# A change to a kernel

A Trainium2 kernel in Tile for eight cores. Each change is traced through the code before it is run; then its result is given, and at the end why.

## The inputs

From the reference program:

~~~python
kernel_name = 'mk_xattn_ffn_d2_seqx_r4_e722a4'
~~~

The reference program's inputs, by name, type and shape, before any split over the cores:

~~~text
x: bfloat16 [4, 512, 512]
ctx_1024: bfloat16 [4, 512, 256]
fside_BxSx2_0: bfloat16 [4, 512, 2]
L0_xattn_Wq: bfloat16 [128, 256]
L0_xattn_bq: bfloat16 [128]
L0_xattn_Wk: bfloat16 [128, 256]
L0_xattn_bk: bfloat16 [128]
L0_ffn_router_weight: bfloat16 [512]
L0_ffn_router_bias: bfloat16 [1]
L0_ffn_w1: bfloat16 [512, 2048]
L0_ffn_b1: bfloat16 [2048]
L0_ffn_w2: bfloat16 [2048, 512]
L0_ffn_b2: bfloat16 [512]
L1_xattn_Wq: bfloat16 [512, 512]
L1_xattn_Wkv: bfloat16 [256, 1024]
L1_xattn_Wout: bfloat16 [512, 512]
L1_xattn_bout: bfloat16 [512]
L1_ffn_weight: bfloat16 [512, 512]
L1_ffn_bias: bfloat16 [512]
~~~

## The kernel

This version passes the check below.

~~~python
import numpy as np
import concourse.bass as bass
from concourse import mybir
from concourse.libnrt import PhysicalAddress, get_dma_mask_from_physical, logical_to_physical_core_id
A = mybir.AluOpType
F = mybir.ActivationFunctionType
AX = mybir.AxisListType
BF = mybir.dt.bfloat16
F32 = mybir.dt.float32
EPS = 1e-5
MAGIC = 12582912.0
GUARD = 0.97 * (60.0 * 4.0) ** 2
def input_shard_spec():
    return {
        "x": (("core_a", "core_b"), "hbm", None),
        "ctx_1024": (("core_a", "core_b"), None, None),
        "fside_BxSx2_0": (("core_a", "core_b"), None, None),
    }
def route_to_rank0(arm, rank):
    base = arm.logical - arm.logical % 8
    dst = logical_to_physical_core_id(base, arm.node_id_4, trn_type="TRN2")
    src = logical_to_physical_core_id(base + rank, arm.node_id_4, trn_type="TRN2")
    return PhysicalAddress.from_phys(dst, node_id=arm.node_id_4), get_dma_mask_from_physical(src, dst)
def kernel(tc, ins, outs):
    nc = tc.nc
    out = outs[0]
    x_in = ins["x"][0]
    ctx_in = ins["ctx_1024"][0]
    pos_in = ins["fside_BxSx2_0"][0]
    bf_np = mybir.dt.np(BF)
    ident_np = np.eye(128, dtype=np.float32).astype(bf_np)
    freqs = 10000.0 ** (-np.arange(4, dtype=np.float64) / 4.0) / (2.0 * np.pi)
    f8 = np.repeat(freqs, 2)
    sgn = np.tile(np.array([-1.0, 1.0]), 4)
    cst = np.zeros((128, 36), np.float32)
    cst[:, 0:16] = np.tile(f8 * sgn, 2)[None]
    cst[:, 16:32] = np.tile(f8, 2)[None]
    for i in range(4):
        cst[:, 32 + i] = (np.arange(128) // 16) % 4 == i
    ident_d = nc.inline_tensor(ident_np, name="ident_c")
    cst_d = nc.inline_tensor(cst, name="cst_c")
    pid = nc.vector.partition_id()
    ENG = mybir.EngineType
    with (
        tc.sbuf_pool(name="sb", bufs=1) as sb,
        tc.sbuf_pool(name="wk", bufs=2) as wk,
        tc.sbuf_pool(name="pt", bufs=3) as ptp,
        tc.psum_pool(name="lg", bufs=2) as lgp,
        tc.psum_pool(name="mm", bufs=3) as mmp,
        tc.psum_pool(name="avp", bufs=1) as avp,
    ):
        def mm_ps(dt=F32):
            return mmp.tile([128, 512] if dt == F32 else [128, 1024], dt, name="mm")
        def lg_ps():
            return lgp.tile([128, 1024], F32, name="lg")
        def vcopy(d, s):
            nc.vector.tensor_copy(d, s)
        def acopy(d, s):
            nc.scalar.copy(d, s)
        cstt = sb.tile([128, 36], F32, name="cstt")
        pos = sb.tile([128, 4, 2], BF, name="pos")
        ident = sb.tile([128, 128], BF, name="ident")
        ctx_sb = sb.tile([128, 4, 256], BF, name="ctx_sb")
        wqk = sb.tile([128, 2, 256], BF, name="wqk")
        bqk = sb.tile([128, 2], BF, name="bqk")
        x_sb = sb.tile([128, 2, 512], BF, name="x_sb")
        wkv = sb.tile([128, 2, 1024], BF, name="wkv")
        w1 = sb.tile([128, 4, 2048], BF, name="w1")
        b1r = sb.tile([16, 128], BF, name="b1r")
        bc = sb.tile([128, 4, 512], BF, name="bc")
        rb = sb.tile([128, 1], BF, name="rb")
        w2 = sb.tile([128, 16, 512], BF, name="w2")
        wq1 = sb.tile([128, 4, 512], BF, name="wq1")
        wl = sb.tile([128, 4, 512], BF, name="wl")
        wout = sb.tile([128, 4, 512], BF, name="wout")
        every = [sb.tile([128, 2, 8, 256], BF, name=f"every{t}") for t in range(2)]
        mine = [sb.tile([128, 512], BF, name=f"mine{t}") for t in range(2)]
        ov = out.rearrange("b (h t p) d -> p t (b h) d", h=2, t=2)
        with (tc.collective(replica_groups=[list(range(8))], shared_outs=[every[0][:], every[1][:]], sems=4) as cc,
              tc.manual_schedule(engines={ENG.PE, ENG.Activation, ENG.SP, ENG.DVE, ENG.Pool})):
            nc.sync.dma_start(out=ctx_sb[:], in_=ctx_in.rearrange("(k p) c -> p k c", p=128))
            nc.scalar.dma_start(out=ident[:], in_=ident_d[:, :])
            nc.scalar.dma_start(out=wqk[:, 1, :], in_=ins["L0_xattn_Wk"][:, :])
            nc.sync.dma_start(out=wqk[:, 0, :], in_=ins["L0_xattn_Wq"][:, :])
            nc.scalar.dma_start(out=pos[:], in_=pos_in.rearrange("(k p) c -> p k c", p=128))
            nc.scalar.dma_start(out=cstt[:], in_=cst_d[:, :])
            nc.scalar.preload_act_table(F.Exp)
            nc.gpsimd.dma_start(out=bqk[:, 1:2], in_=ins["L0_xattn_bk"][:].unsqueeze(1))
            nc.gpsimd.dma_start(out=bqk[:, 0:1], in_=ins["L0_xattn_bq"][:].unsqueeze(1))
            nc.sync.dma_start(out=wkv[:, :, 512:1024], in_=ins["L1_xattn_Wkv"].rearrange("(k p) c -> p k c", p=128)[:, :, 512:1024])
            nc.sync.dma_start(out=x_sb[:], in_=x_in.rearrange("(t p) d -> p t d", p=128))
            nc.sync.dma_start(out=wkv[:, :, 0:512], in_=ins["L1_xattn_Wkv"].rearrange("(k p) c -> p k c", p=128)[:, :, 0:512])
            nc.gpsimd.dma_start(out=b1r[:], in_=ins["L0_ffn_b1"].rearrange("(j p) -> j p", p=128))
            nc.gpsimd.dma_start(out=rb[:], in_=ins["L0_ffn_router_bias"][:].partition_broadcast(128))
            nc.gpsimd.dma_start(out=bc[:, 3, :], in_=ins["L0_ffn_router_weight"][:].partition_broadcast(128))
            for k in range(4):
                nc.sync.dma_start(out=w1[:, k, :], in_=ins["L0_ffn_w1"][k * 128:(k + 1) * 128, :])
            nc.sync.dma_start(out=bc[:, 0, :], in_=ins["L0_ffn_b2"][:].partition_broadcast(128))
            for k in range(4):
                nc.sync.dma_start(out=w2[:, 4 * k:4 * k + 4, :], in_=ins["L0_ffn_w2"][k * 512:(k + 1) * 512, :].rearrange("(k p) c -> p k c", p=128))
            nc.sync.dma_start(out=wq1[:], in_=ins["L1_xattn_Wq"].rearrange("(k p) c -> p k c", p=128))
            nc.sync.dma_start(out=bc[:, 1, :], in_=ins["L1_xattn_bout"][:].partition_broadcast(128))
            nc.sync.dma_start(out=wl[:], in_=ins["L1_ffn_weight"].rearrange("(k p) c -> p k c", p=128))
            nc.sync.dma_start(out=wout[:], in_=ins["L1_xattn_Wout"].rearrange("(k p) c -> p k c", p=128))
            nc.sync.dma_start(out=bc[:, 2, :], in_=ins["L1_ffn_bias"][:].partition_broadcast(128))
            neghalf = sb.tile([128, 1], F32, name="neghalf")
            nc.vector.memset(neghalf[:], -0.5)
            ones_f = sb.tile([128, 128], F32, name="ones_f")
            nc.vector.memset(ones_f[:], 1.0 / (512.0 * 512.0))
            vp = sb.tile([128, 4, 32, 18], BF, name="vp")
            nc.gpsimd.memset(vp[:, :, :, 16:18], 1.0)
            def transpose_to(ps, srcs, o=0):
                for i, s in enumerate(srcs):
                    nc.tensor.transpose(ps[:, o + i * 128:o + (i + 1) * 128], s, ident[:])
            def ln_st(pieces, tag):
                n = len(pieces)
                st = wk.tile([128, n, 6], F32, name="st_" + tag)
                for i, s in enumerate(pieces):
                    nc.vector.bn_stats(st[:, i, :], s)
                return st, tag
            def ln_ag(st, tag):
                mv = wk.tile([128, 2], F32, name="mv_" + tag)
                rs = wk.tile([128, 1], F32, name="rs_" + tag)
                nm = wk.tile([128, 1], F32, name="nm_" + tag)
                nc.vector.bn_aggr(mv[:], st[:])
                nc.vector.tensor_scalar_add(mv[:, 1:2], mv[:, 1:2], EPS)
                nc.gpsimd.tensor_tensor(rs[:], mv[:, 1:2], neghalf[:], op=A.pow)
                return mv, rs, nm
            def ln_s(pieces, tag):
                return ln_ag(*ln_st(pieces, tag))
            def ln_f(mv, rs, nm):
                nc.vector.tensor_scalar(nm[:], mv[:, 0:1], rs[:], -1.0, op0=A.mult, op1=A.mult)
                return rs, nm
            def ln_a(pieces, tag):
                return ln_f(*ln_s(pieces, tag))
            def ln_h(src, rs, nm, h, act=True):
                nc.vector.tensor_scalar(h[:, 0:256], src[:, 0:256], rs[:], nm[:], op0=A.mult, op1=A.add)
                if act:
                    nc.scalar.activation(h[:, 256:512], src[:, 256:512], F.Identity, bias=nm[:], scale=rs[:])
                else:
                    nc.vector.tensor_scalar(h[:, 256:512], src[:, 256:512], rs[:], nm[:], op0=A.mult, op1=A.add)
            def ln_t(h, hT, act=True):
                hTf = hT.rearrange("p a b -> p (a b)")
                if not act:
                    ps = mm_ps(BF)
                    transpose_to(ps, [h[:, i * 128:(i + 1) * 128] for i in range(4)])
                    vcopy(hTf, ps[:, 0:512])
                    return
                for o in range(2):
                    ps = mm_ps(BF)
                    transpose_to(ps, [h[:, (2 * o + i) * 128:(2 * o + i + 1) * 128] for i in range(2)])
                    (acopy if o else vcopy)(hTf[:, 256 * o:256 * o + 256], ps[:, 0:256])
            def ln_b(src, rs, nm, h, hT, act=True):
                ln_h(src, rs, nm, h, act)
                ln_t(h, hT, act)
            ctxT = sb.tile([128, 2, 512], BF, name="ctxT")
            wqkT = sb.tile([128, 4, 128], BF, name="wqkT")
            for j in range(2):
                ps = mm_ps(BF)
                transpose_to(ps, [ctx_sb[:, k, j * 128:(j + 1) * 128] for k in range(4)])
                (vcopy if j == 0 else acopy)(ctxT[:, j, :], ps[:, 0:512])
            wps = mm_ps(BF)
            transpose_to(wps, [wqk[:, 1, j * 128:(j + 1) * 128] for j in range(2)])
            vcopy(wqkT[:, 2:4, :].rearrange("p a b -> p (a b)"), wps[:, 0:256])
            posf = sb.tile([128, 4, 2], F32, name="posf")
            ang = sb.tile([128, 4, 2, 16], F32, name="ang")
            kk = sb.tile([128, 4, 2, 16], F32, name="kk")
            sc = sb.tile([128, 4, 2, 16], BF, name="sc")
            scq = sb.tile([128, 2, 2, 16], BF, name="scq")
            bqkf = sb.tile([128, 2], F32, name="bqkf")
            nc.vector.tensor_copy(bqkf[:], bqk[:])
            h0 = sb.tile([128, 2, 512], BF, name="h0")
            h0T = sb.tile([128, 2, 4, 128], BF, name="h0T")
            qkT = sb.tile([128, 2, 512], BF, name="qkT")
            for i in (1, 0):
                ps = mm_ps()
                for j in range(2):
                    nc.tensor.matmul(ps[:], lhsT=wqkT[:, 2 * i + j, :], rhs=ctxT[:, j, :], start=j == 0, stop=j == 1)
                if i == 1:
                    nc.vector.tensor_scalar(qkT[:, i, :], ps[:], bqkf[:, i:i + 1], None, op0=A.add)
                    wps = mm_ps(BF)
                    transpose_to(wps, [wqk[:, 0, j * 128:(j + 1) * 128] for j in range(2)])
                    acopy(wqkT[:, 0:2, :].rearrange("p a b -> p (a b)"), wps[:, 0:256])
                else:
                    nc.scalar.activation(qkT[:, i, :], ps[:], F.Identity, bias=bqkf[:, i:i + 1])
            kraw = sb.tile([128, 4, 512], BF, name="kraw")
            kro = sb.tile([128, 4, 512], BF, name="kro")
            ksw = sb.tile([128, 4, 512], BF, name="ksw")
            kr = sb.tile([128, 4, 512], BF, name="kr")
            def kv_mm(ps, k, v):
                for j in range(2):
                    nc.tensor.matmul(ps, lhsT=ctxT[:, j, k * 128:(k + 1) * 128], rhs=wkv[:, j, 512 * v:512 * v + 512], start=j == 0, stop=j == 1)
            def v_ev(ps, k, eng):
                (vcopy if eng else acopy)(vp[:, k, :, 0:16], ps.rearrange("p (h e) -> p h e", h=32))
            def k_ev(ps, k):
                nc.scalar.copy(kraw[:, k, :], ps)
            def rope(eng, dst, sw, src, cs):
                n = src.shape[1]
                eng[0].tensor_tensor(dst, src, cs[:, 0, :].unsqueeze(1).to_broadcast([128, n, 16]), op=A.mult)
                s4 = src.rearrange("p h (a b) -> p h a b", b=2)
                w4 = sw.rearrange("p h (a b) -> p h a b", b=2)
                c4 = cs[:, 1, :].rearrange("p (a b) -> p a b", b=2)
                for b in range(2):
                    eng[1].tensor_tensor(w4[:, :, :, b], s4[:, :, :, 1 - b], c4[:, :, b].unsqueeze(1).to_broadcast([128, n, 8]), op=A.mult)
            def k_rope(k):
                v = lambda a: a.rearrange("p (h e) -> p h e", h=32)
                rope((nc.vector, nc.gpsimd), v(kro[:, k, :]), v(ksw[:, k, :]), v(kraw[:, k, :]), sc[:, k])
                nc.vector.tensor_tensor(kro[:, k, :], kro[:, k, :], ksw[:, k, :], op=A.add)
            def k_T(k, eng):
                ps = mm_ps(BF)
                transpose_to(ps, [kro[:, k, c * 128:(c + 1) * 128] for c in range(4)])
                (vcopy if eng else acopy)(kr[:, :, k * 128:(k + 1) * 128], ps[:, 0:512].rearrange("p (c n) -> p c n", c=4))
            attT = sb.tile([128, 4, 512], BF, name="attT")
            en = [lg_ps() for _ in range(2)]
            eps_ = [en[m // 2][:, 512 * (m % 2):512 * (m % 2) + 512] for m in range(4)]
            v0 = mm_ps()
            kv_mm(v0[:], 0, 1)
            en.append(None)
            for m in range(4):
                nc.tensor.matmul(eps_[m], lhsT=qkT[:, 0, m * 128:(m + 1) * 128], rhs=qkT[:, 1, :], start=True, stop=True)
            ats = [sb.tile([128, 512], BF, name=f"at{m}") for m in range(4)]
            nms = [wk.tile([128, 1], F32, name=f"nm{m}") for m in range(4)]
            sms = [wk.tile([128, 1], F32, name=f"sm{m}") for m in range(4)]
            xps = [None, None]
            atp = [None] * 4
            def at_max(m):
                nc.vector.tensor_reduce(nms[m][:], eps_[m], axis=AX.X, op=A.max, negate=True)
            def at_exp(m):
                nc.scalar.activation(ats[m][:], eps_[m], F.Exp, bias=nms[m][:], accum_out=sms[m][:])
            def at_norm(m):
                nc.vector.reciprocal(sms[m][:], sms[m][:])
                nc.vector.tensor_scalar_mul(ats[m][:], ats[m][:], sms[m][:])
            def at_T(m):
                atp[m] = mm_ps(BF)
                transpose_to(atp[m], [ats[m][:, n * 128:(n + 1) * 128] for n in range(4)])
            def at_copy(m, eng):
                (vcopy if eng else acopy)(attT[:, :, m * 128:(m + 1) * 128], atp[m][:, 0:512].rearrange("p (a b) -> p a b", a=4))
            def h0_apply(t):
                nc.vector.tensor_scalar(h0[:, t, :], x_sb[:, t, :], l0[t][1][:], l0[t][2][:], op0=A.mult, op1=A.add)
            def h0_T(t):
                ps = mm_ps(BF)
                transpose_to(ps, [h0[:, t, i * 128:(i + 1) * 128] for i in range(4)])
                acopy(h0T[:, t].rearrange("p a b -> p (a b)"), ps[:, 0:512])
            def x1_id(t):
                xps[t] = avp.tile([128, 512], F32, name="av") if t == 0 else mm_ps()
                nc.tensor.matmul(xps[t][:], lhsT=ident[:], rhs=x_sb[:, t, :], start=True, stop=False, skip_group_check=True)
            def x1_mm(m, t):
                for n in range(4):
                    nc.tensor.matmul(xps[t][:, m * 128:(m + 1) * 128], lhsT=h0T[:, t, n, :], rhs=attT[:, n, m * 128:(m + 1) * 128],
                                     start=False, stop=n == 3, skip_group_check=True)
            b1c = sb.tile([128, 16], F32, name="b1c")
            l0 = [ln_s([x_sb[:, t, :]], "l0") for t in range(2)]
            nc.gpsimd.tensor_copy(posf[:], pos[:])
            for s in range(2):
                nc.gpsimd.tensor_tensor(
                    ang[:, :, s].rearrange("p c (a b) -> p c a b", a=2),
                    cstt[:, 16 - 16 * s:32 - 16 * s].rearrange("p (a b) -> p a b", a=2).unsqueeze(1).to_broadcast([128, 4, 2, 8]),
                    posf[:].unsqueeze(3).to_broadcast([128, 4, 2, 8]), op=A.mult)
            nc.gpsimd.tensor_scalar(ang[:, :, 0, :], ang[:, :, 0, :], 0.25, None, op0=A.add)
            nc.gpsimd.tensor_scalar(kk[:], ang[:], MAGIC, -MAGIC, op0=A.add, op1=A.add)
            nc.gpsimd.tensor_tensor(ang[:], ang[:], kk[:], op=A.subtract)
            at_max(0)
            ln_f(*l0[0])
            h0_apply(0)
            v_ev(v0[:], 0, 0)
            at_exp(0)
            at_max(1)
            h0_T(0)
            at_exp(1)
            bps = mm_ps(BF)
            nc.tensor.transpose(bps[:, 0:16], b1r[:], ident[0:16, 0:16])
            at_norm(0)
            at_max(2)
            at_norm(1)
            x1_id(0)
            at_T(0)
            at_exp(2)
            vps = lg_ps()
            for i in range(2):
                kv_mm(vps[:, 512 * i:512 * i + 512], 1 + i, 1)
            at_max(3)
            nc.vector.tensor_copy(b1c[:], bps[:, 0:16])
            at_copy(0, 0)
            at_T(1)
            at_copy(1, 1)
            ln_f(*l0[1])
            at_exp(3)
            v_ev(vps[:, 0:512], 1, 0)
            h0_apply(1)
            at_norm(2)
            x1_mm(0, 0)
            at_T(2)
            at_copy(2, 0)
            h0_T(1)
            x1_mm(1, 0)
            at_norm(3)
            at_T(3)
            at_copy(3, 1)
            v_ev(vps[:, 512:1024], 2, 0)
            x1_mm(2, 0)
            x1_id(1)
            x1_mm(0, 1)
            x1_mm(1, 1)
            x1_mm(3, 0)
            x1_mm(2, 1)
            x1_mm(3, 1)
            nc.scalar.activation(sc[:], ang[:], F.Sin, scale=2.0 * np.pi * 0.9999998)
            nc.scalar.preload_act_table(F.Gelu_apprx_tanh)
            h1 = sb.tile([128, 2, 512], BF, name="h1")
            h1T = sb.tile([128, 2, 4, 128], BF, name="h1T")
            s1 = sb.tile([128, 2, 512], F32, name="s1")
            sig = sb.tile([128, 2], F32, name="sig")
            st1 = [ln_st([xps[t][:, 0:256], xps[t][:, 256:512]], "l1") for t in range(1)]
            l1 = [ln_ag(*st1[0])]
            st1.append(ln_st([xps[1][:, 0:256], xps[1][:, 256:512]], "l1"))
            kps = lg_ps()
            for i in range(2):
                kv_mm(kps[:, 512 * i:512 * i + 512], i, 0)
            ln_f(*l1[0])
            ln_b(xps[0][:], l1[0][1], l1[0][2], h1[:, 0, :], h1T[:, 0])
            l1.append(ln_ag(*st1[1]))
            k_ev(kps[:, 0:512], 0)
            k_ev(kps[:, 512:1024], 1)
            nc.vector.tensor_copy(scq[:], sc[:, bass.ds((pid & 1) * 2, 2)])
            x2 = sb.tile([128, 2, 512], F32, name="x2")
            x2b = sb.tile([128, 2, 512], BF, name="x2b")
            h2 = sb.tile([128, 2, 512], BF, name="h2")
            h2T = sb.tile([128, 2, 4, 128], BF, name="h2T")
            gT = sb.tile([128, 2, 16, 128], BF, name="gT")
            def ffn1(t, q):
                ps = mm_ps() if q == 2 else lgp.tile([128, 512], F32, name="lg")
                for jj in range(4):
                    f = 4 * q + jj
                    for k in range(4):
                        nc.tensor.matmul(ps[:, jj * 128:jj * 128 + 128], lhsT=w1[:, k, f * 128:(f + 1) * 128], rhs=h1T[:, t, k, :],
                                         start=k == 0, stop=k == 3, skip_group_check=True)
                for jj in range(4):
                    f = 4 * q + jj
                    nc.scalar.activation(gT[:, t, f, :], ps[:, jj * 128:jj * 128 + 128], F.Gelu_apprx_tanh, bias=b1c[:, f:f + 1])
            hbs = [wk.tile([128, 1], F32, name=f"hb{t}") for t in range(2)]
            def router(t):
                sco = wk.tile([128, 1], F32, name="sco")
                junk = wk.tile([128, 512], BF, name="junk")
                nc.vector.scalar_tensor_tensor(junk[:], h1[:, t, :], 1.0, bc[:, 3, :], op0=A.mult, op1=A.mult, accum_out=sco[:])
                nc.vector.tensor_scalar(hbs[t][:], sco[:], rb[:], 0.5, op0=A.add, op1=A.mult)
                nc.scalar.activation(hbs[t][:], hbs[t][:], F.Tanh)
            def resid(t):
                nc.vector.tensor_tensor(s1[:, t, :], xps[t][:], h1[:, t, :], op=A.add)
                nc.vector.tensor_scalar(sig[:, t:t + 1], hbs[t][:], 0.5, 0.5, op0=A.mult, op1=A.add)
                nc.vector.scalar_tensor_tensor(s1[:, t, :], bc[:, 0, :], sig[:, t:t + 1], s1[:, t, :], op0=A.mult, op1=A.add)
            ps2 = {}
            def ffn2_mm(t, hh, f0, f1):
                if f0 == 0:
                    ps2[t, hh] = mm_ps()
                cs = slice(256 * hh, 256 * hh + 256)
                for f in range(f0, f1):
                    nc.tensor.matmul(ps2[t, hh][:, 0:256], lhsT=gT[:, t, f, :], rhs=w2[:, f, cs], start=f == 0, stop=f == 15)
            def ffn2_out(t, hh):
                cs = slice(256 * hh, 256 * hh + 256)
                nc.vector.scalar_tensor_tensor(x2[:, t, cs], ps2[t, hh][:, 0:256], sig[:, t:t + 1], s1[:, t, cs], op0=A.mult, op1=A.add)
            qm = sb.tile([128, 2, 4, 4, 128], BF, name="qm")
            qro = sb.tile([128, 2, 512], BF, name="qro")
            qsw = sb.tile([128, 2, 512], BF, name="qsw")
            absum = sb.tile([128, 4], F32, name="absum")
            abs1 = sb.tile([128, 1], F32, name="abs1")
            wsc = sb.tile([128, 3], F32, name="wsc")
            wg = sb.tile([128, 4, 512], BF, name="wg")
            wn = sb.tile([128, 4, 512], BF, name="wn")
            def tern_a(k):
                nc.vector.tensor_reduce(absum[:, k:k + 1], wl[:, k, :], axis=AX.X, op=A.add, apply_absolute_value=True)
            def tern_b():
                sc_ps = mm_ps()
                nc.vector.tensor_reduce(abs1[:], absum[:], axis=AX.X, op=A.add)
                nc.tensor.matmul(sc_ps[:, 0:1], lhsT=ones_f[:], rhs=abs1[:], start=True, stop=True)
                nc.vector.tensor_scalar(wsc[:, 0:1], sc_ps[:, 0:1], -1.0, None, op0=A.mult)
                nc.vector.tensor_scalar(wsc[:, 1:2], sc_ps[:, 0:1], 1e-10, 0.5, op0=A.add, op1=A.mult)
                nc.vector.tensor_scalar(wsc[:, 2:3], sc_ps[:, 0:1], 1e-10, -0.5, op0=A.add, op1=A.mult)
            def tern_c(k):
                nc.vector.tensor_scalar(wg[:, k, :], wl[:, k, :], wsc[:, 1:2], None, op0=A.is_gt)
                nc.vector.scalar_tensor_tensor(wn[:, k, :], wl[:, k, :], wsc[:, 2:3], wg[:, k, :], op0=A.is_lt, op1=A.subtract)
            attn = sb.tile([128, 2, 512], BF, name="attn")
            aT = sb.tile([128, 2, 4, 128], BF, name="aT")
            qps = {}
            qps = [None, None]
            def q_mm(t, c0, c1):
                if c0 == 0:
                    qps[t] = mm_ps()
                cs = slice(128 * c0, 128 * c1)
                for k in range(4):
                    nc.tensor.matmul(qps[t][:, cs], lhsT=h2T[:, t, k, :], rhs=wq1[:, k, cs], start=k == 0, stop=k == 3, skip_group_check=True)
            def q_rope(t, c0, c1):
                v = lambda a: a[:, 128 * c0:128 * c1].rearrange("p (h e) -> p h e", e=16)
                rope((nc.vector, nc.vector), v(qro[:, t, :]), v(qsw[:, t, :]), v(qps[t][:]), scq[:, t])
                cs = slice(128 * c0, 128 * c1)
                nc.vector.tensor_tensor(qro[:, t, cs], qro[:, t, cs], qsw[:, t, cs], op=A.add)
            def q_T(t, c, both=False):
                ps = mm_ps(BF)
                transpose_to(ps, [qro[:, t, c * 128:(c + 1) * 128]])
                for i in range(4):
                    m = cstt[:, 32 + i:33 + i]
                    if both and i % 2:
                        nc.scalar.mul(qm[:, t, c, i, :], ps[:, 0:128], m)
                    else:
                        nc.vector.tensor_scalar_mul(qm[:, t, c, i, :], ps[:, 0:128], m)
            router(0)
            ffn1(0, 0)
            ln_f(*l1[1])
            ln_h(xps[1][:], l1[1][1], l1[1][2], h1[:, 1, :])
            ffn1(0, 1)
            ln_t(h1[:, 1, :], h1T[:, 1])
            k_rope(0)
            router(1)
            resid(0)
            ffn1(0, 2)
            resid(1)
            ffn1(0, 3)
            k_rope(1)
            def k_new(k):
                ps = mm_ps()
                kv_mm(ps[:], k, 0)
                k_ev(ps[:], k)
            k_new(2)
            tern_a(0)
            ffn2_mm(0, 0, 0, 16)
            ffn2_out(0, 0)
            k_new(3)
            k_rope(2)
            ffn2_mm(0, 1, 0, 16)
            tern_a(1)
            ffn2_out(0, 1)
            l2 = ln_s([x2[:, 0, 0:256], x2[:, 0, 256:512]], "l2")
            ps = mm_ps()
            kv_mm(ps[:], 3, 1)
            v_ev(ps[:], 3, 0)
            k_T(0, 1)
            ffn1(1, 0)
            ln_f(*l2)
            ln_h(x2[:, 0, :], l2[1], l2[2], h2[:, 0, :])
            k_rope(3)
            k_T(1, 1)
            ffn1(1, 1)
            ln_t(h2[:, 0, :], h2T[:, 0])
            tern_a(2)
            tern_a(3)
            ffn1(1, 2)
            q_mm(0, 0, 1)
            k_T(2, 1)
            q_rope(0, 0, 1)
            ffn1(1, 3)
            q_T(0, 0)
            nc.scalar.preload_act_table(F.Exp)
            nc.gpsimd.tensor_tensor(x2b[:, 0, :], x2[:, 0, :], bc[:, 1, :], op=A.add)
            k_T(3, 1)
            q_mm(0, 1, 4)
            q_rope(0, 1, 4)
            units = [(t, c, kc) for t in range(2) for c in range(4) for kc in range(4)]
            lgs = {}
            avs = {}
            pTs = {}
            def logits(u):
                t, c, kc = units[u]
                lg = lg_ps()
                for g in range(2):
                    nc.tensor.matmul(lg[:, 512 * g:512 * g + 512], lhsT=kr[64 * g:64 * g + 64, c, kc * 128:(kc + 1) * 128],
                                     rhs=qm[64 * g:64 * g + 64, t, c, :, :].rearrange("p i n -> p (i n)"), start=True, stop=True)
                lgs[u] = lg
            def expo(u):
                pT = ptp.tile([128, 8, 128], BF, name="pT")
                nc.scalar.activation(pT[:].rearrange("p a b -> p (a b)"), lgs[u][:], F.Exp, scale=0.25)
                pTs[u] = pT
            def av_mm(u):
                t, c, kc = units[u]
                if kc == 0:
                    avs[t, c] = avp.tile([128, 8, 64], F32, name="av")
                av = avs[t, c]
                for hl in range(8):
                    nc.tensor.matmul(av[:, hl, 0:17], lhsT=pTs[u][:, hl, :], rhs=vp[:, kc, 8 * c + hl, 0:17],
                                     start=kc == 0 and hl == 0, stop=kc == 3, skip_group_check=True)
                if kc == 3:
                    rden = wk.tile([128, 8], F32, name="rden")
                    nc.vector.reciprocal(rden[:], av[:, :, 16])
                    nc.vector.tensor_tensor(attn[:, t, c * 128:(c + 1) * 128].rearrange("p (h e) -> p h e", h=8), av[:, :, 0:16],
                                            rden[:].unsqueeze(2).to_broadcast([128, 8, 16]), op=A.mult)
            def a_T(t, cs):
                ps = mm_ps(BF)
                transpose_to(ps, [attn[:, t, c * 128:(c + 1) * 128] for c in cs])
                vcopy(aT[:, t, cs[0]:cs[-1] + 1, :].rearrange("p a b -> p (a b)"), ps[:, 0:128 * len(cs)])
            wT = sb.tile([128, 4, 512], BF, name="wT")
            def tern_d(i):
                ps = mm_ps(BF)
                transpose_to(ps, [wn[:, o, i * 128:(i + 1) * 128] for o in range(4)])
                vcopy(wT[:, i, :], ps[:, 0:512])
            sqk = sb.tile([128, 512], F32, name="sqk")
            sqq = sb.tile([128, 512], F32, name="sqq")
            n2k = sb.tile([128, 4], F32, name="n2k")
            n2 = sb.tile([128, 2], BF, name="n2")
            g1 = sb.tile([1, 2], F32, name="g1")
            safe = [sb.tile([1, 1], mybir.dt.int32, name=f"safe{t}") for t in range(2)]
            n2s = sb.tile([128, 32], F32, name="n2s")
            def guard_sq(dst, src):
                nc.gpsimd.tensor_tensor(dst[:], src, src, op=A.mult)
            def guard_max(dst, sq):
                nc.vector.tensor_reduce(n2s[:], sq[:].rearrange("p (h e) -> p h e", e=16), axis=AX.X, op=A.add)
                nc.vector.tensor_reduce(dst, n2s[:], axis=AX.X, op=A.max)
            def guard_k(k):
                guard_sq(sqk, kro[:, k, :])
                guard_max(n2k[:, k:k + 1], sqk)
            def guard_q(t):
                guard_sq(sqq, qro[:, t, :])
                guard_max(n2[:, 1:2], sqq)
                if t == 0:
                    nc.vector.tensor_reduce(n2[:, 0:1], n2k[:], axis=AX.X, op=A.max)
            def guard_f(t):
                ps = mm_ps(BF)
                for i in range(2):
                    nc.tensor.transpose(ps[0:1, i * 128:(i + 1) * 128], n2[:, i:i + 1], ident[:])
                nc.vector.tensor_reduce(g1[:], ps[0:1, 0:256].rearrange("p (a n) -> p a n", a=2), axis=AX.X, op=A.max)
                nc.vector.tensor_tensor(g1[:, 0:1], g1[:, 0:1], g1[:, 1:2], op=A.mult)
                nc.vector.tensor_scalar(safe[t][:], g1[:, 0:1], GUARD, None, op0=A.is_le)
            def fallback(t):
                ok = nc.values_load(safe[t][0:1, 0:1], engines={ENG.PE, ENG.Activation, ENG.DVE}, min_val=0, max_val=1,
                                    skip_runtime_bounds_check_because="it is the result of a comparison, 0 or 1")
                with tc.If(ok < 1):
                    for c in range(4):
                        for hl in range(8):
                            g, i = hl // 4, hl % 4
                            lg = mm_ps()
                            nc.tensor.matmul(lg[:], lhsT=qm[64 * g:64 * g + 64, t, c, i, :], rhs=kr[64 * g:64 * g + 64, c, :], start=True, stop=True)
                            nm = wk.tile([128, 1], F32, name="fnm")
                            p = wk.tile([128, 512], BF, name="fp")
                            pT = wk.tile([128, 4, 128], BF, name="fpT")
                            nc.vector.tensor_reduce(nm[:], lg[:], axis=AX.X, op=A.max)
                            nc.vector.tensor_scalar(nm[:], nm[:], -0.25, None, op0=A.mult)
                            nc.scalar.activation(p[:], lg[:], F.Exp, bias=nm[:], scale=0.25)
                            tp = mm_ps(BF)
                            transpose_to(tp, [p[:, k * 128:(k + 1) * 128] for k in range(4)])
                            vcopy(pT[:].rearrange("p a b -> p (a b)"), tp[:, 0:512])
                            av = mm_ps()
                            for k in range(4):
                                nc.tensor.matmul(av[:, 0:17], lhsT=pT[:, k, :], rhs=vp[:, k, 8 * c + hl, 0:17], start=k == 0, stop=k == 3)
                            rd = wk.tile([128, 1], F32, name="frd")
                            nc.vector.reciprocal(rd[:], av[:, 16:17])
                            o = 128 * c + 16 * hl
                            nc.vector.tensor_scalar_mul(attn[:, t, o:o + 16], av[:, 0:16], rd[:])
                    tp = mm_ps(BF)
                    transpose_to(tp, [attn[:, t, c * 128:(c + 1) * 128] for c in range(4)])
                    vcopy(aT[:, t].rearrange("p a b -> p (a b)"), tp[:, 0:512])
                    out_all(t)
            x3b = sb.tile([128, 2, 512], F32, name="x3b")
            h3 = sb.tile([128, 2, 512], BF, name="h3")
            h3T = sb.tile([128, 2, 4, 128], BF, name="h3T")
            ops = {}
            def out_mm(t, cs):
                if t not in ops:
                    ops[t] = mm_ps()
                    nc.tensor.matmul(ops[t][:], lhsT=ident[:], rhs=x2b[:, t, :], start=True, stop=False)
                for c in cs:
                    nc.tensor.matmul(ops[t][:], lhsT=aT[:, t, c, :], rhs=wout[:, c, :], start=False, stop=c == 3)
            def out_all(t):
                nc.tensor.matmul(ops[t][:], lhsT=ident[:], rhs=x2b[:, t, :], start=True, stop=False)
                for c in range(4):
                    nc.tensor.matmul(ops[t][:], lhsT=aT[:, t, c, :], rhs=wout[:, c, :], start=False, stop=c == 3)
            l3 = {}
            def tail_ln(t):
                l3[t] = ln_s([ops[t][:]], "l3")
            def tail_h(t, act):
                ln_f(*l3[t])
                ln_h(ops[t][:], l3[t][1], l3[t][2], h3[:, t, :], act)
            def tail_T(t, act):
                ln_t(h3[:, t, :], h3T[:, t], act)
            def x3_bias(t):
                nc.vector.tensor_tensor(x3b[:, t, :], ops[t][:], bc[:, 2, :], op=A.add)
            fps = {}
            def fin_mm(t, hh):
                fps[t, hh] = mm_ps()
                cs = slice(256 * hh, 256 * hh + 256)
                for i in range(4):
                    nc.tensor.matmul(fps[t, hh][:, 0:256], lhsT=h3T[:, t, i, :], rhs=wT[:, i, cs], start=i == 0, stop=i == 3)
                nc.vector.scalar_tensor_tensor(mine[t][:, cs], fps[t, hh][:, 0:256], wsc[:, 0:1], x3b[:, t, cs], op0=A.mult, op1=A.add)
            def gather(t):
                for arm in tc.SwitchCoreId([mybir.EngineType.Pool, mybir.EngineType.SP]):
                    rank = arm.logical % 8
                    dst, mask = route_to_rank0(arm, rank)
                    for hh in range(2):
                        cs = slice(256 * hh, 256 * hh + 256)
                        sem = cc.sems[2 * t + hh]
                        if rank:
                            cc.remote_dma(every[t][:, hh, rank, :], mine[t][:, cs], remote_sem=sem,
                                          pid=dst.pnc, routing_id=dst.rid, dma_engine_mask=mask)
                        else:
                            if hh == 0:
                                cc.wait_entry_barrier(synchronizes=[every[t][:]])
                            total = sum(bin(route_to_rank0(arm, r)[1]).count("1") for r in range(1, 8))
                            nc.sync.dma_start(out=ov[:, t, 0, cs], in_=mine[t][:, cs])
                            cc.wait_inc(sem, total, acquire=[every[t][:, hh]])
                            nc.sync.dma_start(out=ov[:, t, 1:8, cs], in_=every[t][:, hh, 1:8, :])
            L = lambda f, *a: (lambda: f(*a))
            l2b = {}
            def ln2_a():
                l2b[1] = ln_s([x2[:, 1, 0:256], x2[:, 1, 256:512]], "l2")
            def ln2_c():
                ln_t(h2[:, 1, :], h2T[:, 1], False)
            def ln2_b():
                ln_f(*l2b[1])
                ln_h(x2[:, 1, :], l2b[1][1], l2b[1][2], h2[:, 1, :], False)
                nc.gpsimd.tensor_tensor(x2b[:, 1, :], x2[:, 1, :], bc[:, 1, :], op=A.add)
            def tern_h(i, a):
                if a == 0:
                    tps[i] = mm_ps(BF)
                transpose_to(tps[i], [wn[:, o, i * 128:(i + 1) * 128] for o in (2 * a, 2 * a + 1)], 256 * a)
                if a == 1:
                    vcopy(wT[:, i, :], tps[i][:, 0:512])
            tps = {}
            fill = {
                0: [L(q_T, 0, 1), L(ffn2_mm, 1, 0, 8, 12)],
                1: [L(ffn2_mm, 1, 0, 12, 16), L(ffn2_out, 1, 0)],
                2: [L(ffn2_mm, 1, 1, 0, 5)],
                3: [L(ffn2_mm, 1, 1, 5, 10), L(q_T, 0, 2)],
                4: [L(ffn2_mm, 1, 1, 10, 16), L(ffn2_out, 1, 1), L(ln2_a)],
                5: [L(tern_b), L(guard_k, 0)],
                6: [L(ln2_b)],
                7: [L(q_T, 0, 3), L(guard_k, 1)],
                8: [L(ln2_c)],
                9: [L(a_T, 0, [0]), L(guard_k, 2)],
                10: [L(q_mm, 1, 0, 1), L(q_mm, 1, 1, 2), L(q_rope, 1, 0, 1)],
                11: [L(q_mm, 1, 2, 4), L(q_rope, 1, 1, 4)],
                12: [L(q_T, 1, 0), L(guard_k, 3)],
                13: [L(q_T, 1, 1)],
                14: [L(a_T, 0, [1, 2]), L(guard_q, 0)],
                15: [L(tern_c, 0)],
                16: [L(q_T, 1, 2)],
                17: [L(a_T, 0, [3]), L(tern_c, 1)],
                18: [L(out_mm, 0, [0]), L(guard_f, 0)],
                19: [L(out_mm, 0, [1, 2]), L(tern_c, 2)],
                20: [L(out_mm, 0, [3]), L(fallback, 0), L(tail_ln, 0), L(tern_c, 3)],
                21: [L(tern_h, 0, 0), L(tern_h, 0, 1)],
                22: [L(guard_q, 1), L(tail_h, 0, False), L(q_T, 1, 3)],
                23: [L(tern_h, 1, 0), L(tern_h, 1, 1)],
                24: [L(tern_h, 2, 0), L(tern_h, 2, 1)],
                25: [L(tail_T, 0, False), L(x3_bias, 0)],
                26: [L(guard_f, 1), L(tern_h, 3, 0), L(tern_h, 3, 1)],
                27: [L(fin_mm, 0, 0)],
                28: [L(fin_mm, 0, 1), L(gather, 0)],
                29: [L(a_T, 1, [0, 1, 2])],
                30: [L(out_mm, 1, [0, 1])],
                31: [L(out_mm, 1, [2])],
            }
            n = len(units)
            logits(0)
            ffn2_mm(1, 0, 0, 4)
            logits(1)
            ffn2_mm(1, 0, 4, 8)
            for u in range(n):
                expo(u)
                if u + 2 < n:
                    logits(u + 2)
                av_mm(u)
                for f in fill.get(u, []):
                    f()
            a_T(1, [3])
            out_mm(1, [3])
            fallback(1)
            tail_ln(1)
            tail_h(1, True)
            tail_T(1, True)
            x3_bias(1)
            fin_mm(1, 0)
            fin_mm(1, 1)
            gather(1)
~~~

## The check

Each version is built for the chip and then run in the instruction-level simulator with its race detector on. The run must end, and the outputs must be finite and agree with the reference within bounds. A version can fail by a data race, a semaphore race, a deadlock, NaN or inf, wrong values, a read of memory that it has not written, or a refusal by the build. The simulator fills memory that was never written with NaN and refuses most reads of bytes that still belong to an earlier tile. Tile gives a tile its slot at its first write; tiles of one tag take their slots in the order in which the code first writes them, while other ready work may be reordered; a deadlock over slots is found when the kernel is built. The race detector takes semaphore waits and drains, with what follows from them, as order. Queue order serves between TensorE's matmuls and transposes, except in the row-tile case below; on another engine it does not order a compute instruction's write after an earlier compute instruction's read, whatever the distance. It also counts as data races, when nothing orders them, two engines on one PSUM bank and 32-partition quadrant, reads included; two matmuls from different row tiles of one tiling mode into one bank and quadrant; and two Pool instructions in which different Q7 cores both read or both write the same 16 partitions, the cores being counted from each operand's start partition. A wait on an engine's compute instruction covers its earlier compute instructions. Most reads of SBUF or PSUM bytes last written under another tensor's name are refused, padding included.

## Change 1, to the kernel above

~~~diff
--- before.py
+++ after.py
@@ -517,49 +517,56 @@
                 nc.vector.tensor_reduce(g1[:], ps[0:1, 0:256].rearrange("p (a n) -> p a n", a=2), axis=AX.X, op=A.max)
                 nc.vector.tensor_tensor(g1[:, 0:1], g1[:, 0:1], g1[:, 1:2], op=A.mult)
                 nc.vector.tensor_scalar(safe[t][:], g1[:, 0:1], GUARD, None, op0=A.is_le)
+            oks = {}
+            def guard_l(t):
+                oks[t] = nc.values_load(safe[t][0:1, 0:1], min_val=0, max_val=1,
+                                        skip_runtime_bounds_check_because="it is the result of a comparison, 0 or 1")
             def fallback(t):
-                ok = nc.values_load(safe[t][0:1, 0:1], engines={ENG.PE, ENG.Activation, ENG.DVE}, min_val=0, max_val=1,
-                                    skip_runtime_bounds_check_because="it is the result of a comparison, 0 or 1")
-                with tc.If(ok < 1):
-                    for c in range(4):
+                lg, tp = mm_ps(), mm_ps(BF)
+                with tc.If(oks[t] < 1):
+                    with tc.For_i(0, 4) as c:
+                        kc = wk.tile([128, 512], BF, name="fkc")
+                        qc = wk.tile([128, 4, 128], BF, name="fqc")
+                        vc = wk.tile([128, 4, 8, 18], BF, name="fvc")
+                        ac = wk.tile([128, 128], BF, name="fac")
+                        vcopy(kc[:].unsqueeze(1), kr[:, bass.ds(c, 1), :])
+                        vcopy(qc[:].unsqueeze(1), qm[:, t, bass.ds(c, 1), :, :])
+                        vcopy(vc[:], vp[:, :, bass.ds(c * 8, 8), :])
                         for hl in range(8):
                             g, i = hl // 4, hl % 4
-                            lg = mm_ps()
-                            nc.tensor.matmul(lg[:], lhsT=qm[64 * g:64 * g + 64, t, c, i, :], rhs=kr[64 * g:64 * g + 64, c, :], start=True, stop=True)
+                            nc.tensor.matmul(lg[:], lhsT=qc[64 * g:64 * g + 64, i, :], rhs=kc[64 * g:64 * g + 64, :], start=True, stop=True)
                             nm = wk.tile([128, 1], F32, name="fnm")
                             p = wk.tile([128, 512], BF, name="fp")
                             pT = wk.tile([128, 4, 128], BF, name="fpT")
                             nc.vector.tensor_reduce(nm[:], lg[:], axis=AX.X, op=A.max)
                             nc.vector.tensor_scalar(nm[:], nm[:], -0.25, None, op0=A.mult)
                             nc.scalar.activation(p[:], lg[:], F.Exp, bias=nm[:], scale=0.25)
-                            tp = mm_ps(BF)
                             transpose_to(tp, [p[:, k * 128:(k + 1) * 128] for k in range(4)])
                             vcopy(pT[:].rearrange("p a b -> p (a b)"), tp[:, 0:512])
-                            av = mm_ps()
+                            av = lg
                             for k in range(4):
-                                nc.tensor.matmul(av[:, 0:17], lhsT=pT[:, k, :], rhs=vp[:, k, 8 * c + hl, 0:17], start=k == 0, stop=k == 3)
+                                nc.tensor.matmul(av[:, 0:17], lhsT=pT[:, k, :], rhs=vc[:, k, hl, 0:17], start=k == 0, stop=k == 3)
                             rd = wk.tile([128, 1], F32, name="frd")
                             nc.vector.reciprocal(rd[:], av[:, 16:17])
-                            o = 128 * c + 16 * hl
-                            nc.vector.tensor_scalar_mul(attn[:, t, o:o + 16], av[:, 0:16], rd[:])
-                    tp = mm_ps(BF)
+                            nc.vector.tensor_scalar_mul(ac[:, 16 * hl:16 * hl + 16], av[:, 0:16], rd[:])
+                        vcopy(attn[:, t, bass.ds(c * 128, 128)], ac[:])
                     transpose_to(tp, [attn[:, t, c * 128:(c + 1) * 128] for c in range(4)])
                     vcopy(aT[:, t].rearrange("p a b -> p (a b)"), tp[:, 0:512])
-                    out_all(t)
+                    out_start(t)
             x3b = sb.tile([128, 2, 512], F32, name="x3b")
             h3 = sb.tile([128, 2, 512], BF, name="h3")
             h3T = sb.tile([128, 2, 4, 128], BF, name="h3T")
             ops = {}
+            def out_start(t):
+                nc.tensor.matmul(ops[t][:], lhsT=ident[:], rhs=x2b[:, t, :], start=True, stop=False, skip_group_check=True)
+                for c in range(3):
+                    nc.tensor.matmul(ops[t][:], lhsT=aT[:, t, c, :], rhs=wout[:, c, :], start=False, stop=False, skip_group_check=True)
             def out_mm(t, cs):
                 if t not in ops:
                     ops[t] = mm_ps()
-                    nc.tensor.matmul(ops[t][:], lhsT=ident[:], rhs=x2b[:, t, :], start=True, stop=False)
+                    nc.tensor.matmul(ops[t][:], lhsT=ident[:], rhs=x2b[:, t, :], start=True, stop=False, skip_group_check=True)
                 for c in cs:
-                    nc.tensor.matmul(ops[t][:], lhsT=aT[:, t, c, :], rhs=wout[:, c, :], start=False, stop=c == 3)
-            def out_all(t):
-                nc.tensor.matmul(ops[t][:], lhsT=ident[:], rhs=x2b[:, t, :], start=True, stop=False)
-                for c in range(4):
-                    nc.tensor.matmul(ops[t][:], lhsT=aT[:, t, c, :], rhs=wout[:, c, :], start=False, stop=c == 3)
+                    nc.tensor.matmul(ops[t][:], lhsT=aT[:, t, c, :], rhs=wout[:, c, :], start=False, stop=c == 3, skip_group_check=True)
             l3 = {}
             def tail_ln(t):
                 l3[t] = ln_s([ops[t][:]], "l3")
@@ -628,11 +635,11 @@
                 13: [L(q_T, 1, 1)],
                 14: [L(a_T, 0, [1, 2]), L(guard_q, 0)],
                 15: [L(tern_c, 0)],
-                16: [L(q_T, 1, 2)],
+                16: [L(q_T, 1, 2), L(guard_f, 0)],
                 17: [L(a_T, 0, [3]), L(tern_c, 1)],
-                18: [L(out_mm, 0, [0]), L(guard_f, 0)],
+                18: [L(out_mm, 0, [0]), L(guard_l, 0)],
                 19: [L(out_mm, 0, [1, 2]), L(tern_c, 2)],
-                20: [L(out_mm, 0, [3]), L(fallback, 0), L(tail_ln, 0), L(tern_c, 3)],
+                20: [L(fallback, 0), L(out_mm, 0, [3]), L(tail_ln, 0), L(tern_c, 3)],
                 21: [L(tern_h, 0, 0), L(tern_h, 0, 1)],
                 22: [L(guard_q, 1), L(tail_h, 0, False), L(q_T, 1, 3)],
                 23: [L(tern_h, 1, 0), L(tern_h, 1, 1)],
@@ -640,7 +647,7 @@
                 25: [L(tail_T, 0, False), L(x3_bias, 0)],
                 26: [L(guard_f, 1), L(tern_h, 3, 0), L(tern_h, 3, 1)],
                 27: [L(fin_mm, 0, 0)],
-                28: [L(fin_mm, 0, 1), L(gather, 0)],
+                28: [L(fin_mm, 0, 1), L(gather, 0), L(guard_l, 1)],
                 29: [L(a_T, 1, [0, 1, 2])],
                 30: [L(out_mm, 1, [0, 1])],
                 31: [L(out_mm, 1, [2])],
@@ -658,8 +665,8 @@
                 for f in fill.get(u, []):
                     f()
             a_T(1, [3])
+            fallback(1)
             out_mm(1, [3])
-            fallback(1)
             tail_ln(1)
             tail_h(1, True)
             tail_T(1, True)
~~~

### Trace

1. Hunks in order.
- `guard_l(t)` is new. It loads `safe[t]` with no `engines=` argument and stores the value in `oks[t]`.
- `fallback(t)` takes two tiles of tag "mm" (`lg`, `tp`) before `tc.If(oks[t] < 1)`, and its loop over c becomes `tc.For_i(0, 4)`. New `wk` tags are `fkc`, `fqc`, `fvc` and `fac`; `av` becomes an alias of `lg`.
- `out_all` becomes `out_start` (identity plus c = 0..2). `out_mm` gains `skip_group_check=True`.
- `fill`: `guard_f(0)` moves from unit 18 to 16. `guard_l(0)` is at 18, and at 20 the fallback precedes `out_mm(0, [3])`. `guard_l(1)` is at 28 after `gather(0)`.
- Tail: `fallback(1)` precedes `out_mm(1, [3])`.

2. Who writes `safe[t]` before the load? For t=0, `guard_k(0..3)` runs at units 5, 7, 9 and 12 and fills the four columns of `n2k`. `guard_q(0)` at 14 writes `n2[:, 1:2]` and `n2[:, 0:1]`. `guard_f(0)` at 16 transposes both columns, fills `g1[:]` and writes `safe[0]`; `guard_l(0)` at 18 reads it. For t=1, `guard_q(1)` is at 22, `guard_f(1)` at 26 and `guard_l(1)` at 28. Column 0 of `n2` stays the key maximum. `safe[0]` and `safe[1]` are separate tiles, so the earlier write is never overwritten.

3. Does `qro` hold all of t=0 at unit 14? `q_rope(0, 0, 1)` and `q_rope(0, 1, 4)` precede the unit loop. For t=1, the ropes are at 10 and 11. `kro` is complete after `k_rope(3)`. No part of the guard is stale.

4. The load now covers every engine. Is that needed and legal? A `For_i` back edge is an all-engine barrier, so each engine needs the branch value. The operand is a [1,1] int32 SBUF word, which Pool may read, and no PSUM is involved. DVE writes `safe[t]`, and Tile places the waits for each reader.

5. Can SP hold up the load at 28? On rank 0, `gather(0)` makes SP wait at `cc.wait_inc(sem, total, ...)` before it reaches `guard_l(1)`. Those increments come from ranks 1..7 sending `mine[0]`, which depends on `fin_mm(0, 0)` and `fin_mm(0, 1)` on those cores. Neither needs rank 0 to reach the second If; the entry-barrier wait on rank 0 is ahead in the same arm. SP therefore arrives late, without a cycle. PE, ScalarE and DVE need only `safe[1]`; Pool, like SP, has `gather(0)` ahead of its load.

6. Slots of "mm", three buffers. At unit 20 the order of first writes from unit 16 on is: `q_T(1, 2)` ps and `guard_f(0)` ps at 16, `a_T(0, [3])` ps at 17, `ops[0]` at 18, then `lg` and `tp` inside the If, then `tps[0]` at 21. `ops[0]` lives until `x3_bias(0)` at 25. With `ops[0]`, `lg` and `tp` live, three slots are used and nothing else is requested inside the body: the old per-head `mm_ps()` calls are gone. After the If both are released, and `tps[0]` takes a slot. At the tail, the order is `ops[1]` (unit 30), `a_T(1, [3])` ps, which is freed by its `vcopy`, then `lg`, `tp`. Again three. `fps` of t=0 were consumed at 27 and 28.

7. Are `lg` and `tp` safe across loop trips, since their first write lies inside the loop? `lg` is fully written by the logits matmul before each read, and `tp` columns 0:512 are written by four transposes before `vcopy`. After the loop `tp` is rewritten by transposes of `attn` before its read. The back edge is a drain plus barrier, so trip c+1 does not overtake trip c. How the builder treats a tile allocated outside and first written inside is unprinted; both handles come from outside the body.

8. Does `av = lg` lose data? Head hl: matmul to `lg` (512 columns), max on DVE, Exp on ScalarE into `p`. Transposes read `p`, `vcopy` makes `pT`, then the AV matmul writes `lg[:, 0:17]` with `start=k == 0`. The AV matmul depends on `pT`, hence on `p`, hence on the end of the read of `lg`; the logits are dead. `start` clears the bank's bits, as the PSUM page of the Trainium skill states, and columns 0:17 then accumulate over k = 0..3. Column 16 is the denominator.

9. Row tiles: hl=3 uses partitions 0:64, hl=4 uses 64:128, and both write the bank of `lg`. Between them lie the full-height AV matmuls and the DVE reads `reciprocal` and `tensor_scalar_mul`, which the next logits matmul must wait for as WAR. That wait closes the two-row-tile conflict.

10. Shapes for c = 0, 2, 3. `kr[:, bass.ds(c, 1), :]` is [128,1,512] against `kc[:].unsqueeze(1)` [128,1,512]. `qm[:, t, ds, :, :]` is [128,1,4,128] against the same. `vp[:, :, bass.ds(c * 8, 8), :]` covers heads 0..7, 16..23, 24..31: [128,4,8,18], inside 32. Columns 16:18 were set to one by the memset and 0:16 by `v_ev` for k = 0..3. `attn` offsets are 0, 256, 384, width 128, inside 512. `ac` is filled by hl = 0..7, 16 columns each. All is written before it is read.

11. Accumulation of `ops[t]`. Normal path t=0: identity and c=0 at 18, c=1,2 at 19, then c=3 with `stop=True` at 20. If the branch runs, `out_start` restarts the bank with `start=True`, adds c=0..2 from the new `aT`, and `out_mm(0, [3])` adds the new c=3. Tail t=1: c=0,1 at 30, 2 at 31, `a_T(1, [3])`, If, then c=3. Each path has exactly four terms plus identity. `skip_group_check` is needed for `out_start`'s restart of a still open group and does not alter flags. No other matmul starts in that bank while the tile lives.

12. Space. The new tags add 1024 + 1024 + 1152 + 256 = 3456 bytes, twice: 6912. The `sb` tiles sum to about 185,300 bytes, `pt` to 6144, the large `wk` tags to 6144, small padded tiles to about 2,600. With the addition, about 207,100 of about 212,800 usable bytes: roughly 5.6 KiB remain. It fits unless the collective reserves space not printed.

13. Semaphores: the loop's resets sit in the branch. With the guard true they do not run, and the gather's semaphores come from `cc.sems`, which the body does not touch. How the builder balances Tile's counts over a skipped loop is not printed.

14. Weighing: no certain fault was met. The riskiest new access is the reuse of `lg` as logits and AV accumulator across row tiles, closed by the DVE reads `reciprocal(rd[:], av[:, 16:17])` and `tensor_scalar_mul(ac[...])`. The remaining doubt is the builder's handling of a loop in an If inside a manual schedule. The forecast is a pass.

Verdict before the run: it passes the check (chance of passing: 72 in 100).

### Result

The version passed the check.

## Why change 1 passed

A near version deadlocked:

~~~text
concourse.bass_interp.DeadlockException: Deadlock detected!
Tile mm_1258 (needed by I-1239, BassTileLoopBlock from kernel.py::526) is waiting for a slot of tag 'mm' (without tag= or offset=, a tile's tag is its name) of pool 'mm' (bufs=3); only 1 of that tag's slots is held (by mm_1194), but this control-flow block can't start until as many are free as its body uses.
If the tiles on a line above must be live at the same time, raise bufs= for their tag or give some of them another tag.
Core 0 deadlocked waiting for tile slot mm_1258 (space=PSUM, bytes=262144, tag=Some("mm_mm_109")) in instruction I-1239
[cut]
~~~

From that version to this one:

~~~diff
--- before.py
+++ after.py
@@ -523,4 +523,5 @@
                                         skip_runtime_bounds_check_because="it is the result of a comparison, 0 or 1")
             def fallback(t):
+                lg, tp = mm_ps(), mm_ps(BF)
                 with tc.If(oks[t] < 1):
                     with tc.For_i(0, 4) as c:
@@ -534,5 +535,4 @@
                         for hl in range(8):
                             g, i = hl // 4, hl % 4
-                            lg = mm_ps()
                             nc.tensor.matmul(lg[:], lhsT=qc[64 * g:64 * g + 64, i, :], rhs=kc[64 * g:64 * g + 64, :], start=True, stop=True)
                             nm = wk.tile([128, 1], F32, name="fnm")
@@ -542,8 +542,7 @@
                             nc.vector.tensor_scalar(nm[:], nm[:], -0.25, None, op0=A.mult)
                             nc.scalar.activation(p[:], lg[:], F.Exp, bias=nm[:], scale=0.25)
-                            tp = mm_ps(BF)
                             transpose_to(tp, [p[:, k * 128:(k + 1) * 128] for k in range(4)])
                             vcopy(pT[:].rearrange("p a b -> p (a b)"), tp[:, 0:512])
-                            av = mm_ps()
+                            av = lg
                             for k in range(4):
                                 nc.tensor.matmul(av[:, 0:17], lhsT=pT[:, k, :], rhs=vc[:, k, hl, 0:17], start=k == 0, stop=k == 3)
@@ -552,5 +551,4 @@
                             nc.vector.tensor_scalar_mul(ac[:, 16 * hl:16 * hl + 16], av[:, 0:16], rd[:])
                         vcopy(attn[:, t, bass.ds(c * 128, 128)], ac[:])
-                    tp = mm_ps(BF)
                     transpose_to(tp, [attn[:, t, c * 128:(c + 1) * 128] for c in range(4)])
                     vcopy(aT[:, t].rearrange("p a b -> p (a b)"), tp[:, 0:512])
~~~

The riskiest place is the "mm" pool, `bufs=3`. When `fallback(t)` is reached, `ops[t]` already holds one slot: `out_mm(0, [0])` or `out_mm(1, [0, 1])` made it earlier. It cannot be given up, because `out_mm(t, [3])`, `tail_ln`, `tail_h` and `x3_bias` still use it after the fallback. Two slots are left for the new `tc.For_i(0, 4)`.

`lg, tp = mm_ps(), mm_ps(BF)` and `av = lg` keep the loop body to two tiles, so two free slots suffice.

The near version called `mm_ps()` for `lg`, `tp` and `av` inside the loop. Its message states the deciding rule: the block "can't start until as many are free as its body uses". The waiting instruction is a `BassTileLoopBlock`, and one slot is held, by `mm_1194`, likely an `ops[t]`. Three were needed and two were free, and the holder's release lies behind the block.

The original kernel had the same three calls, but in an unrolled `tc.If` with no loop block.

Sharing `lg` is sound. The AV matmul overwrites logits only after `pT`, hence after the Exp that read them. The next head's logits wait for `reciprocal` and `tensor_scalar_mul`, which also separates the two row tiles. Whether the simulated inputs entered the branch is not shown.

On a chip. No chip run of this version is shown, and a pass in the simulator leaves that open.

The trace in hindsight. Step 6 decided it: `ops[t]`, `lg` and `tp` make three slots. It did not state the rule about starting the loop block, which only the near version's message gives.

Step 5 is false in "SP waits at `cc.wait_inc(sem, total, ...)`". That call executes nothing; the later DMA reading `every[t][:, hh, 1:8, :]` waits.

Step 12's "about 185,300" is low: the `sb` tiles sum to 185,694 bytes before padding. With 6144, 6144, about 2,050 and 6912 the total is about 206,900, so it still fits.

Step 4's claim that leaving Pool and SP out makes engines disagree is a guess; no run shows it.

The pass settles step 7's and step 13's builder doubts as to building; values inside the branch are not shown to have run.

To carry over. When a runtime loop is put round code that allocates tiles, count the slots per tag that its body takes for tiles first written in it against those free while tiles needed after the loop stay live: by the message, the block starts only when that many are free.
